# Phase-one block sums of the GNN layer: order of one-hots, PSUM accumulation and evacuation across PE and DVE

A Trainium2 kernel in raw Bass, reviewed for correctness before it was run.

## The reference

~~~python
import numpy as np
import jax
import jax.numpy as jnp
def _softmax(x, axis=-1):
    return jax.nn.softmax(x, axis=axis)
def _gelu(x):
    return jax.nn.gelu(x, approximate=True)
def _silu(x):
    return jax.nn.silu(x)
def _sigmoid(x):
    return jax.nn.sigmoid(x)
def _layernorm(x, axis=-1, eps=1e-05):
    m = jnp.mean(x, axis=axis, keepdims=True)
    v = jnp.var(x, axis=axis, keepdims=True)
    return (x - m) / jnp.sqrt(v + eps)
def _scatter_add(tgt, idx, src, axis=0):
    return tgt.at[idx].add(src)
def _segment_sum(src, seg, n):
    return jax.ops.segment_sum(src, seg, n)
kernel_name = 'mk_gnn_preln_d1_gnn_r32_bc9a25'
def setup_inputs(seed: int=0):
    np.random.seed(seed)
    _w = jnp.asarray
    def _rec_inputs():
        import jax
        import jax.numpy as jnp
        _gk = jax.random.key(seed)
        x = -0.0005121 + 1.001 * jax.random.normal(jax.random.fold_in(_gk, 1), (3125, 64), jnp.float32)
        _s = jax.random.randint(jax.random.fold_in(_gk, 2), (25000,), 0, 3125, jnp.int32)
        _d = jax.random.randint(jax.random.fold_in(_gk, 3), (25000,), 0, 3125, jnp.int32)
        _loop = jnp.arange(3125, dtype=jnp.int32)
        src = jnp.concatenate([_s, _d, _loop])
        dst = jnp.concatenate([_d, _s, _loop])
        _o = jnp.argsort(dst, stable=True)
        src = src[_o]
        dst = dst[_o]
        edge_attr_64 = 0.000189758 + 1.00013 * jax.random.normal(jax.random.fold_in(_gk, 12), (53125, 64), jnp.float32)
        return (x, src, dst, edge_attr_64)
    x, src, dst, edge_attr_64 = _rec_inputs()
    def _L0_gnn_setup():
        import jax, jax.numpy as jnp
        import numpy as np
        N_NODES = 50000
        N_EDGES = 25000
        IN_NODE = 64
        IN_EDGE = 64
        HIDDEN = 128
        OUT_NODE = 64
        def _linear_params(key, fan_in, fan_out):
            k1, k2 = jax.random.split(key)
            bound = 1.0 / np.sqrt(fan_in)
            W = jax.random.uniform(k1, (fan_out, fan_in), jnp.float32, -bound, bound)
            b = jax.random.uniform(k2, (fan_out,), jnp.float32, -bound, bound)
            return (W, b)
        key = jax.random.key(seed)
        ks = jax.random.split(key, 10)
        src_node_features = jax.random.normal(ks[0], (N_NODES, IN_NODE), jnp.float32)
        edge_index = jax.random.randint(ks[1], (2, N_EDGES), 0, N_NODES, dtype=jnp.int32).astype(jnp.int64)
        edge_attr = jax.random.normal(ks[2], (N_EDGES, IN_EDGE), jnp.float32)
        u = jax.random.normal(ks[3], (1, 16), jnp.float32)
        batch = jnp.zeros((N_NODES,), jnp.int64)
        W1a, b1a = _linear_params(ks[4], IN_NODE + IN_EDGE, HIDDEN)
        W1b, b1b = _linear_params(ks[5], HIDDEN, OUT_NODE)
        W2a, b2a = _linear_params(ks[6], IN_NODE + OUT_NODE, HIDDEN)
        W2b, b2b = _linear_params(ks[7], HIDDEN, OUT_NODE)
        Wr, br = _linear_params(ks[8], OUT_NODE + IN_NODE, OUT_NODE)
        return {'src_node_features': src_node_features, 'edge_index': edge_index, 'edge_attr': edge_attr, 'u': u, 'batch': batch, 'W1a': W1a, 'b1a': b1a, 'W1b': W1b, 'b1b': b1b, 'W2a': W2a, 'b2a': b2a, 'W2b': W2b, 'b2b': b2b, 'Wr': Wr, 'br': br}
    _L0_gnn_all = _L0_gnn_setup()
    _L0_gnn_in = {k: v for k, v in _L0_gnn_all.items() if k in ('u', 'W1a', 'b1a', 'W1b', 'b1b', 'W2a', 'b2a', 'W2b', 'b2b', 'Wr', 'br')}
    del _L0_gnn_all
    return {'x': x, 'src': src, 'dst': dst, 'edge_attr_64': edge_attr_64, 'L0_gnn_u': _L0_gnn_in['u'], 'L0_gnn_W1a': _L0_gnn_in['W1a'], 'L0_gnn_b1a': _L0_gnn_in['b1a'], 'L0_gnn_W1b': _L0_gnn_in['W1b'], 'L0_gnn_b1b': _L0_gnn_in['b1b'], 'L0_gnn_W2a': _L0_gnn_in['W2a'], 'L0_gnn_b2a': _L0_gnn_in['b2a'], 'L0_gnn_W2b': _L0_gnn_in['W2b'], 'L0_gnn_b2b': _L0_gnn_in['b2b'], 'L0_gnn_Wr': _L0_gnn_in['Wr'], 'L0_gnn_br': _L0_gnn_in['br']}
def reference(x, src, dst, edge_attr_64, L0_gnn_u, L0_gnn_W1a, L0_gnn_b1a, L0_gnn_W1b, L0_gnn_b1b, L0_gnn_W2a, L0_gnn_b2a, L0_gnn_W2b, L0_gnn_b2b, L0_gnn_Wr, L0_gnn_br):
    import jax
    import jax.numpy as jnp
    def _L0_gnn_ref(src_node_features, edge_index, edge_attr, u, batch, W1a, b1a, W1b, b1b, W2a, b2a, W2b, b2b, Wr, br):
        import jax, jax.numpy as jnp
        import numpy as np
        N_NODES = 50000
        N_EDGES = 25000
        IN_NODE = 64
        IN_EDGE = 64
        HIDDEN = 128
        OUT_NODE = 64
        def _linear_params(key, fan_in, fan_out):
            k1, k2 = jax.random.split(key)
            bound = 1.0 / np.sqrt(fan_in)
            W = jax.random.uniform(k1, (fan_out, fan_in), jnp.float32, -bound, bound)
            b = jax.random.uniform(k2, (fan_out,), jnp.float32, -bound, bound)
            return (W, b)
        n_nodes = src_node_features.shape[0]
        row, col = (edge_index[0], edge_index[1])
        msg = jnp.concatenate([src_node_features[col], edge_attr], axis=1)
        h = jax.nn.relu(msg @ W1a.T + b1a)
        h = h @ W1b.T + b1b
        sums = jax.ops.segment_sum(h, row, num_segments=n_nodes)
        counts = jax.ops.segment_sum(jnp.ones((h.shape[0],), h.dtype), row, num_segments=n_nodes)
        agg = sums / jnp.maximum(counts, 1.0)[:, None]
        z = jnp.concatenate([src_node_features, agg], axis=1)
        z = jax.nn.relu(z @ W2a.T + b2a)
        z = z @ W2b.T + b2b
        out = jnp.concatenate([z, src_node_features], axis=1) @ Wr.T + br
        return out
    edge_index = jnp.stack([src, dst])
    batch0 = jnp.zeros((3125,), jnp.int32)
    h = jnp.maximum(_layernorm(x, axis=-1), 0.0)
    x = x + _L0_gnn_ref(h, edge_index, edge_attr_64, L0_gnn_u, batch0, L0_gnn_W1a, L0_gnn_b1a, L0_gnn_W1b, L0_gnn_b1b, L0_gnn_W2a, L0_gnn_b2a, L0_gnn_W2b, L0_gnn_b2b, L0_gnn_Wr, L0_gnn_br)
    return x
_drawn_inputs = setup_inputs
def setup_inputs(seed=0):
    import zlib
    import numpy as np
    out = dict(_drawn_inputs(seed))
    spreads = {}
    factors = {'edge_attr_64': 8.0,
     'L0_gnn_W1a': 8.0,
     'L0_gnn_b1a': 31.231,
     'L0_gnn_W1b': 8.0,
     'L0_gnn_b1b': 60.644,
     'L0_gnn_b2a': 28.118,
     'L0_gnn_b2b': 11.325,
     'L0_gnn_br': 4.42}
    for name, (base, spread) in spreads.items():
        noise = np.random.default_rng([zlib.crc32(name.encode()), seed]).standard_normal(out[name].shape)
        drawn = base * np.exp(spread * noise) if base else spread * noise
        out[name] = jnp.asarray(drawn.astype(out[name].dtype))
    for name, factor in factors.items():
        out[name] = (out[name] * factor).astype(out[name].dtype)
    return out
~~~

## The kernel before

This version failed with a data race:

~~~text
PsumBankConflict: PSUM bank conflict (core 0): DVE READ(bank) and the earlier PE WRITE(bank) both use PSUM bank 6, partitions 0-31, and nothing orders them: the earlier instruction is PE instruction #999 and engine DVE is only synchronized with PE instructions through #986. Two engines may not access one 2048-byte PSUM bank within the same 32-partition quadrant at the same time, reads included and whether or not their bytes overlap (here partitions 0-124 on PE and 0-124 on DVE): the bank is one single-ported RAM per partition and the hardware does not arbitrate. On trn2 the NEFF runs to completion and NRT reports TRAINIUM_NC_ERROR_TYPE_PSUM_COLLISION (NRT_EXEC_COMPLETED_WITH_ERR, code 1004), a colliding read can return corrupted data and a colliding Activation or DVE write is mostly dropped; measured for every pairing of a PE write, an Activation read or write and a DVE read or write in one block, clean across quadrants and across banks. Order the two with a semaphore wait, or put them on different banks. (neuron-cc's scheduler fences such pairs, in a pass concourse does not run; Tile serializes the accesses to each PSUM bank.)
Prior Instruction I-2625 :  PE Matmult out=[dt.float32@bank_set+3265:[[4096, 125], [1, 193]]] in=[dt.bfloat16@rows_set+4850:[[10088, 128], [1, 193]], dt.bfloat16@oh2_set+3125:[[6500, 128], [1, 125]]] start_tensor_calc=False stop_tensor_calc=True tile_size=(128, 128) tile_position=(0, 0)  update:S[block_summed]++1
[cut]
~~~

Parts that the change does not touch are left out, as marked.

~~~python
import math
from contextlib import ExitStack
import concourse.bass as bass
from concourse import mybir
def gnn_layer(nc, x, src, dst, edge_attr, W1a, b1a, W1b, b1b, W2a, b2a, W2b, b2b, Wr, br, out):
    f32, i32, bf16 = mybir.dt.float32, mybir.dt.int32, mybir.dt.bfloat16
    ALU, ACT, AX = mybir.AluOpType, mybir.ActivationFunctionType, mybir.AxisListType
    N, D = x.shape
    E = src.shape[0]
    HID = W1a.shape[0]
    NB = 25
    BN = N // NB
    K = 8
    GE = 128 * K
    NG = (E + GE - 1) // GE
    NP = NG // 2
    PK = 2 * K
    LAST = E - (NG - 1) * GE
    LP, LR = LAST // K, LAST % K
    WS = 64
    NWIN = (N - 1) // WS + 1
    HC = (NWIN - 1) * WS + 128
    EPS = 1e-5
    MAGIC = 1.5 * 2 ** 23
    BIG = float(2 ** 18)
    P1 = 18
    BPP = 3
    def capacity(edges):
        mean = edges / NB
        return math.ceil((mean + BN + 4 * math.sqrt(mean)) / 128)
    C1 = capacity(P1 * 2 * GE - N * P1 // NP)
    C2 = capacity(E - P1 * 2 * GE - N * (NP - P1) // NP)
    FILL2 = -(-NB * C2 // (P1 - 1))
    SLOTS1 = NB * C1 * 128
    SLOTS = SLOTS1 + FILL2 * (P1 - 1) * 128
    RW = 3 * D + 2
    AW = 3 * D + 1
    NQ = NB + 1
    with ExitStack() as ctx:
        def sb(name, shape, dt=f32):
            return ctx.enter_context(nc.sbuf_tensor(name, shape, dt))
        def sem(name):
            return ctx.enter_context(nc.semaphore(name))
# ... lines 44 to 70 left out
        b2b_col = sb("b2b_col", [D, 1])
        zeros = sb("zeros", [128, max(C1, FILL2) * RW], bf16)
        xs = sb("xs", [BN, NB, D])
        h = sb("h", [BN, NB, D])
# ... lines 75 to 80 left out
        rest = sb("rest", [128, 2, 512])
        sums = sb("sums", [BN, NB, D + 1])
        part2 = sb("part2", [BN, 4, D])
        cnt = sb("cnt", [BN, 4, 4])
# ... lines 85 to 111 left out
        pay = sb("pay", [128, 2, K, RW], bf16)
        rows = sb("rows", [128, 4, C1, RW], bf16)
        oh2 = sb("oh2", [128, 4, C1, BN], bf16)
        slots_dram = nc.dram_tensor("slots_dram", (SLOTS, RW), bf16, kind="Internal").ap()
        proj_dram = nc.dram_tensor("proj_dram", (N, HID), f32, kind="Internal").ap()
# ... lines 117 to 132 left out
        bank = ctx.enter_context(nc.psum_tensor("bank", [128, 8, 512], f32))
        pT, pM, pR = bank[:, 0, :], bank[:, 1, :], bank[:, 2:4, :]
        pH = bank[:, 4:6, :]
        RANK = bank[:, 7, 0:NQ]
        def acc1(v):
            return bank[0:BN, 6, (v % 2) * AW:(v % 2) * AW + AW]
        def acc2(v):
            return bank[0:BN, 6 - v // 2, (v % 2) * AW:(v % 2) * AW + AW]
        def bucket_rows(a):
            return a.unsqueeze(2).to_broadcast((128, NQ, PK))
        PER_BANK = 7
# ... lines 144 to 146 left out
        names = dict(
# ... lines 148 to 152 left out
            T="edges_transposed", Te="edges_T_evacuated", Rb="rel_spread", oh="onehot_made", H="hidden_made", rl="hidden_relu",
            M="messages_made", hi="messages_high", r1="messages_rest", mid="messages_middle", payd="rows_ready", rc="row_counts",
            rk="ranks_made", rkr="ranks_read", rkd="ranks_moved_on", rkf="ranks_checked", oh2="sum_onehot_made", ag="block_summed",
            ae="block_sum_read", cat="mean_made", hc="h_beside_it", catT="cat_transposed", catE="cat_evacuated", z1="z1_made", z1e="z1_relu", z="z_made",
            ze="z_biased", o="out_made", oe="out_added", out="out_stored", flag="flag_set", gate="passed", pair="rank_step", batch="batch_step",
            again="mean_step")
        S = {k: sem(v) for k, v in names.items()}
# ... lines 160 to 163 left out
        L = {k: sem("slow_" + k) for k in s_names}
# ... lines 165 to 168 left out
        NODE = {k: S[k] for k in n_sem}
        NWT = 10
        PAIR_STEPS = 7
        MEAN_STEPS = 6
        BATCH_STEPS = 4 + MEAN_STEPS
        def edges_of(g):
            return edge_attr[bass.ds(g * GE, GE), :].rearrange("(p k) f -> p k f", k=K)
        def last_edges(sp, done):
            g0 = (NG - 1) * GE
            sp.dma_start(ea[0:LP, 1, :, :], edge_attr[g0:g0 + LP * K, :].rearrange("(p k) f -> p k f", k=K)).then_inc(done, 16)
            sp.dma_start(ea[LP:LP + 1, 1, 0:LR, :], edge_attr[g0 + LP * K:E, :].rearrange("(p k) f -> p k f", k=LR)).then_inc(done, 16)
        def region(ph, b, c):
            first = b * (c * 128) + (SLOTS1 if ph else 0)
            return slots_dram[bass.ds(first, c * 128), :].rearrange("(p t) w -> p t w", t=c)
        batches = [(4 * j, min(4, NB - 4 * j)) for j in range((NB + 3) // 4)]
        NJ = len(batches)
        block = ctx.enter_context(nc.Block())
        @block.sync
        def _(sp):
# ... lines 188 to 201 left out
            for b in range(NB):
                sp.dma_start(region(0, b, C1).rearrange("p t w -> p (t w)"), zeros[:, 0:C1 * RW]).then_inc(S["fill1"], 16)
            def load(g, u):
                sp.wait_ge(S["T"], g - 1)
# ... lines 206 to 208 left out
            with sp.Fori(1, P1) as i:
                load(i * 2 + 2, 0)
                first = (i - 1) * (FILL2 * 128) + SLOTS1
                sp.dma_start(slots_dram[bass.ds(first, FILL2 * 128), :].rearrange("(p t) w -> p (t w)", p=128),
                             zeros[:, 0:FILL2 * RW]).then_inc(S["fill2"], 16)
                load(i * 2 + 3, 1)
            for u in range(2):
                sp.wait_ge(s_sc[u], 16 * K * P1)
            def load_blocks(i, first):
                for v in range(BPP):
                    if not first:
                        sp.wait_ge(S["ag"], (i - P1) * BPP - BPP + v + 1)
                    sp.dma_start(rows[:, v, :, :], region(0, (i - P1) * BPP + v, C1)).then_inc(s_row[v], 16)
            load_blocks(P1, True)
            load(P1 * 2 + 2, 0)
            load(P1 * 2 + 3, 1)
            with sp.Fori(P1 + 1, NP - 2) as i:
                load(i * 2 + 2, 0)
                load_blocks(i, False)
                load(i * 2 + 3, 1)
            load(NG - 2, 0)
            load_blocks(NP - 2, False)
            sp.wait_ge(S["T"], NG - 2)
            last_edges(sp, s_ea[1])
            load_blocks(NP - 1, False)
            done = BPP * (NP - P1)
            for v in range(NB - done):
                sp.wait_ge(S["ag"], done - BPP + v + 1)
                sp.dma_start(rows[:, v, :, :], region(0, done + v, C1)).then_inc(s_row[v], 16)
            for u in range(2):
                sp.wait_ge(s_sc[u], 16 * K * NP)
            def load_batch(b0, n):
                for v in range(n):
                    sp.wait_ge(S["ag"], NB + b0 - 4 + v + 1 if not isinstance(b0, int) or b0 else NB)
                    sp.dma_start(rows[:, v, 0:C2, :], region(1, b0 + v, C2)).then_inc(s_row[v], 16)
            load_batch(0, 4)
            with sp.Fori(1, NJ - 1) as j:
# ... lines 246 to 252 left out
            with sp.If(is_bad > 0):
# ... lines 254 to 258 left out
                def slow_load(g, u):
                    sp.wait_ge(L["used"], g * K - K)
                    sp.dma_start(ea[:, u, :, :], edges_of(g)).then_inc(l_ea[u], 16)
                with sp.Fori(1, NP - 1) as i:
                    slow_load(i * 2, 0)
                    slow_load(i * 2 + 1, 1)
# ... lines 265 to 272 left out
        def _(pool):
            G = nc.gpsimd
# ... lines 275 to 294 left out
            count(bucket_row[:], [[1, NQ]], 0, 0)
            count(base[:, 0, :], [[C1 * 128, NQ]], -1, 0)
            count(base[:, 1, :], [[C2 * 128, NQ]], SLOTS1 - 1, 0)
            G.memset(pay[:], 0.0)
            G.memset(rel[:], 0.0)
# ... lines 300 to 303 left out
            def scatter(i, u):
                pool.wait_ge(S["payd"], i * 2 + u + 1)
                pool.sem_inc(S["gate"], 1)
                for k in range(K):
                    pool.indirect_dma_start(out=slots_dram[:, :], out_offset=bass.IndirectOffsetOnAxis(ap=pos_i[:, u, k:k + 1], axis=0),
                                            in_=pay[:, u, k, :], in_offset=None, bounds_check=SLOTS - 1, oob_is_err=False
                                            ).then_inc(s_sc[u], 16)
            pool.wait_ge(S["fill1"], 16 * NB)
# ... lines 312 to 314 left out
            pool.wait_ge(S["fill2"], 16 * (P1 - 1))
            with pool.Fori(P1, NP) as i:
                scatter(i, 0)
                scatter(i, 1)
            pool.wait_ge(S["flag"], 1)
            is_bad = pool.value_load(flag[0:1, 0:1], min_val=0, max_val=1)
            with pool.If(is_bad > 0):
# ... lines 322 to 325 left out
                with pool.Fori(0, NG) as g:
                    pool.wait_ge(L["stage"], g + 1)
                    pool.sem_inc(S["gate"], 1)
                    for k in range(K):
                        pool.indirect_dma_start(out=pg[:, k, :], out_offset=None, in_=proj_dram,
                                                in_offset=bass.IndirectOffsetOnAxis(ap=dst_now[:, k:k + 1], axis=0)
                                                ).then_inc(l_g[k], 16)
            pool.sem_inc(S["gate"], 1)
        @block.vector
        def _(dve):
            V = nc.vector
# ... lines 337 to 344 left out
            dve.wait_ge(S["x_in"], 16)
            link(V.tensor_reduce(stat[:, 0, :], xs[:], axis=AX.X, op=ALU.add))
            link(V.tensor_scalar(stat[:, 0, :], stat[:, 0, :], 1.0 / D, None, ALU.mult))
            link(V.tensor_tensor(xc[:], xs[:], stat[:, 0, :].unsqueeze(2).to_broadcast(bc), ALU.subtract))
            dve.wait_ge(S["sq"], 1)
            link(V.tensor_reduce(stat[:, 1, :], ot[:], axis=AX.X, op=ALU.add))
            link(V.tensor_scalar(stat[:, 1, :], stat[:, 1, :], 1.0 / D, EPS, ALU.mult, ALU.add))
            dve.wait_ge(S["floats"], 1)
            dstF = idx_f[:, 1, :]
            V.tensor_reduce(wstat[:, 0:1], dstF, axis=AX.X, op=ALU.min)
            link(V.tensor_reduce(wstat[:, 1:2], dstF, axis=AX.X, op=ALU.max))
            link(V.tensor_scalar(wstat[:, 2:3], wstat[:, 0:1], 1.0 / WS, 0.5 / WS - 0.5, ALU.mult, ALU.add))
            link(V.tensor_scalar(wstat[:, 2:3], wstat[:, 2:3], MAGIC, -MAGIC, ALU.add, ALU.add))
            link(V.tensor_scalar(wstat[:, 0:1], wstat[:, 2:3], float(WS), None, ALU.mult))
            link(V.tensor_tensor(wstat[:, 3:4], wstat[:, 1:2], wstat[:, 0:1], ALU.subtract))
            dve.wait_ge(S["const"], 1)
            V.tensor_scalar(rel[0:NG].rearrange("g r j p -> g p j r"), dstF.rearrange("g (p j r) -> g p j r", j=4, r=2),
                            wstat[:, 0:1], None, ALU.subtract).then_inc(S["wready"], 1)
            dve.wait_ge(S["sd"], 1)
            link(V.reciprocal(stat[:, 3, :], stat[:, 2, :]))
            link(V.tensor_tensor(xc[:], xc[:], stat[:, 3, :].unsqueeze(2).to_broadcast(bc), ALU.mult))
            V.tensor_scalar(h[:], xc[:], 0.0, None, ALU.max).then_inc(S["h"], 1)
            link(V.reciprocal(rec_mark[:], rec_mark[:]))
            V.memset(base[:, :, NB:NQ], BIG)
# ... lines 369 to 379 left out
            V.tensor_copy(win[:], bank[0:1, 3, 0:NG])
            link(V.tensor_reduce(bad[:, 0:1], bank[0:1, 3, 128:128 + NG], axis=AX.X, op=ALU.max))
            link(V.tensor_scalar(bad[:, 0:1], bad[:, 0:1], 127.5, None, ALU.is_gt))
            link(V.tensor_scalar(srcq[:], srcL[:], 1.0 / BN, 0.5 / BN - 0.5, ALU.mult, ALU.add))
            link(V.tensor_scalar(srcq[:], srcq[:], MAGIC, -MAGIC, ALU.add, ALU.add))
            V.tensor_scalar(limit[:, 0:2 * P1, :], srcq[:, 0:2 * P1, :], float(C1 * 128), C1 * 128 - 1.0, ALU.mult, ALU.add)
            V.tensor_scalar(limit[:, 2 * P1:NG, :], srcq[:, 2 * P1:NG, :], float(C2 * 128), SLOTS1 + C2 * 128 - 1.0, ALU.mult, ALU.add)
            link(V.scalar_tensor_tensor(mark[:], srcq[:], -float(BN), srcL[:], ALU.mult, ALU.add))
            V.tensor_scalar(mark[:], mark[:], 1.0, None, ALU.add).then_inc(S["setE"], 1)
            for j, (b0, n) in enumerate(batches):
                dve.wait_ge(S["hTt"], j + 1)
                V.tensor_copy(hT[:, b0 * BN:(b0 + n) * BN], bank[0:D, 4 + j % 4, 0:n * BN]).then_inc(S["hTe"], 1)
            dve.wait_ge(S["w_in"], 16 * NWT)
            V.tensor_tensor(xs[:], xs[:], br_all[0:BN, :].unsqueeze(1).to_broadcast(bc), ALU.add)
            for j in range((NWIN + 3) // 4):
                w0, n = 4 * j, min(4, NWIN - 4 * j)
                rj = rest[:, j % 2, 0:n * 128]
                view = rj.rearrange("p (w h) -> p w h", h=HID)
                dve.wait_ge(S["phi"], j + 1)
                V.tensor_tensor(view, bank[:, 4 + j % 4, 0:n * 128].rearrange("p (w h) -> p w h", h=HID),
                                pwin[:, w0:w0 + n, 0, :], ALU.subtract).then_inc(S["pr1"], 1)
                dve.wait_ge(S["pmid"], j + 1)
                V.tensor_tensor(pwin[:, w0:w0 + n, 2, :], view, pwin[:, w0:w0 + n, 1, :], ALU.subtract).then_inc(S["plo"], 1)
            def chain(i, of, per):
                n = [0]
                def step(ins):
                    n[0] += 1
                    ins.then_inc(of, 1)
                    dve.wait_ge(of, i * per + n[0])
                return step
            def onehot(g, u):
                dve.wait_ge(S["Rb"], g + 1)
                if not isinstance(g, int) or g >= 2:
                    dve.wait_ge(S["H"], (g - 1) * 2)
                V.tensor_scalar(oh[:, u, :, :], pR, place[:], None, ALU.is_equal).then_inc(S["oh"], 1)
            def ranks_a(i, step):
                if not isinstance(i, int) or i:
                    dve.wait_ge(S["payd"], i * 2)
                q = srcq[:, bass.ds(i * 2, 2), :].rearrange("p g k -> p (g k)")
                step(V.tensor_tensor(eq[:], q.unsqueeze(1).to_broadcast((128, NQ, PK)), bucket_rows(bucket_row[:]), ALU.is_equal))
                flat = "p b k -> p (b k)"
                step(V.tensor_tensor_scan(incl[:].rearrange(flat), restart[:].rearrange(flat), eq[:].rearrange(flat), 0.0,
                                          ALU.mult, ALU.add))
                if not isinstance(i, int) or i:
                    dve.wait_ge(S["rkd"], i)
                V.tensor_copy(rowcnt[:], incl[:, :, PK - 1]).then_inc(S["rc"], 1)
            def ranks_b(i, step):
                dve.wait_ge(S["rk"], i + 1)
                step(V.tensor_tensor(slot_t[:], incl[:], bucket_rows(RANK), ALU.add))
                step(V.tensor_tensor(slot_t[:], slot_t[:], eq[:], ALU.mult))
                step(V.tensor_reduce(pos[:, 0, :], slot_t[:].rearrange("p b k -> p k b"), axis=AX.X, op=ALU.add))
                lim = limit[:, bass.ds(i * 2, 2), :].rearrange("p g k -> p (g k)")
                step(V.tensor_tensor(pos[:, 1, :], pos[:, 0, :], lim, ALU.is_gt))
                step(V.scalar_tensor_tensor(pos[:, 2, :], pos[:, 1, :], BIG, pos[:, 0, :], ALU.mult, ALU.add))
            def payload(g, u):
                dve.wait_ge(S["hi"], g + 1)
                m = pM.rearrange("p (k f) -> p k f", f=D)
                V.tensor_tensor(r1[:, u, :, :], m, pay[:, u, :, 0:D], ALU.subtract).then_inc(S["r1"], 1)
                V.tensor_copy(pos_i[:, u, :], pos[:, 2, u * K:(u + 1) * K])
                V.tensor_copy(pay[:, u, :, 3 * D], mark[:, bass.ds(g, 1), :].rearrange("p g k -> p (g k)"))
                dve.wait_ge(S["mid"], g + 1)
                V.tensor_tensor(pay[:, u, :, 2 * D:3 * D], r1[:, u, :, :], pay[:, u, :, D:2 * D], ALU.subtract).then_inc(S["payd"], 1)
            def sum_onehot(n, v, use, c):
                dve.wait_ge(s_row[v], use * 16)
                V.tensor_tensor(oh2[:, v, 0:c, :], mark_row[:].unsqueeze(1).to_broadcast((128, c, BN)),
                                rows[:, v, 0:c, 3 * D:3 * D + 1].to_broadcast((128, c, BN)), ALU.is_equal).then_inc(S["oh2"], 1)
            def take_sum1(n, v):
                dve.wait_ge(S["ag"], n + 1)
                a = acc1(v)
                V.tensor_reduce(sums[:, bass.ds(n, 1), 0:D].rearrange("p a f -> p (a f)"),
                                a[:, 0:3 * D].rearrange("p (c f) -> p f c", c=3), axis=AX.X, op=ALU.add)
                V.tensor_copy(sums[:, bass.ds(n, 1), D], a[:, 3 * D:AW]).then_inc(S["ae"], 1)
            def pair(i, last=False, blocks=None):
                step = chain(i, S["pair"], PAIR_STEPS)
                ranks_a(i, step)
                onehot(i * 2 + 1, 1)
                ranks_b(i, step)
                payload(i * 2, 0)
                if blocks:
                    for v in range(BPP):
                        sum_onehot(None, v, i - (P1 - 1), C1)
                if not last:
                    onehot(i * 2 + 2, 0)
                payload(i * 2 + 1, 1)
                if blocks:
                    for v in range(BPP):
                        take_sum1((i - P1) * BPP + v, v)
            def check_ranks(ph, c):
                link(V.tensor_tensor(region_fill[:], RANK[0:1, :], base[:, ph, :], ALU.subtract))
                link(V.tensor_reduce(bad[:, 1 + ph:2 + ph], region_fill[:, 0:NB], axis=AX.X, op=ALU.max))
                link(V.tensor_scalar(bad[:, 1 + ph:2 + ph], bad[:, 1 + ph:2 + ph], c * 128 + 0.5, None, ALU.is_gt))
            onehot(0, 0)
            pair(0)
            with dve.Fori(1, P1) as i:
                pair(i)
            dve.wait_ge(S["rkd"], P1)
            check_ranks(0, C1)
            V.memset(bad[:, 3:4], 0.0).then_inc(S["rkf"], 1)
            with dve.Fori(P1, NP - 1) as i:
                pair(i, blocks=True)
            pair(NP - 1, last=True, blocks=True)
            n1 = BPP * (NP - P1)
            for v in range(NB - n1):
                sum_onehot(None, v, NP - P1 + 1, C1)
                take_sum1(n1 + v, v)
            dve.wait_ge(S["rkd"], NP)
            check_ranks(1, C2)
            uses = [NP - P1 + 1 if v < NB - n1 else NP - P1 if v < BPP else 0 for v in range(4)]
            assert NB - n1 <= BPP
            def batch_onehots(j, n):
                for v in range(n):
                    sum_onehot(None, v, j + (uses[v] + 1), C2)
            def take_sums2(j, n, step):
                b0 = j * 4
                for v0 in range(0, n, 2):
                    m = min(2, n - v0)
                    dve.wait_ge(S["ag"], b0 + NB + v0 + m)
                    a = bank[0:BN, 6 - v0 // 2, 0:m * AW].rearrange("p (v w) -> p v w", w=AW)
                    step(V.tensor_reduce(part2[:, v0:v0 + m, :], a[:, :, 0:3 * D].rearrange("p v (c f) -> p v f c", c=3), axis=AX.X, op=ALU.add))
                    d = sums[:, bass.ds(b0 + v0, m), :]
                    V.tensor_tensor(d[:, :, D], d[:, :, D], a[:, :, 3 * D], ALU.add)
                    step(V.tensor_tensor(d[:, :, 0:D], d[:, :, 0:D], part2[:, v0:v0 + m, :], ALU.add))
            def means(j, n, step, q):
                d = sums[:, bass.ds(j * 4, n), :]
                step(V.tensor_scalar(cnt[:, 0, 0:n], d[:, :, D], rec_mark[0:BN, :], MAGIC, ALU.mult, ALU.add))
                step(V.tensor_scalar(cnt[:, 1, 0:n], cnt[:, 0, 0:n], -MAGIC, None, ALU.add))
                step(V.tensor_scalar(cnt[:, 2, 0:n], cnt[:, 1, 0:n], 1.0, None, ALU.max))
                step(V.reciprocal(cnt[:, 3, 0:n], cnt[:, 2, 0:n]))
                s = (BN, n, D)
                step(V.tensor_tensor(biased[:, 0:n, :], b1b_all[0:BN, :].unsqueeze(1).to_broadcast(s),
                                     cnt[:, 1, 0:n].unsqueeze(2).to_broadcast(s), ALU.mult))
                step(V.tensor_tensor(biased[:, 0:n, :], biased[:, 0:n, :], d[:, :, 0:D], ALU.add))
                if not isinstance(j, int) or j:
                    dve.wait_ge(q["catT"], j)
                V.tensor_tensor(cat[:, 0:n, D:2 * D], biased[:, 0:n, :],
                                cnt[:, 3, 0:n].unsqueeze(2).to_broadcast(s), ALU.mult).then_inc(q["cat"], 1)
            def node(j, n, q):
                dve.wait_ge(q["catT"], j + 1)
                V.tensor_copy(catT[:, 0:n * BN], bank[:, 0, 0:n * BN]).then_inc(q["catE"], 1)
                dve.wait_ge(q["z"], j + 1)
                V.tensor_scalar(zT[:, 0:n * BN], bank[0:D, 2, 0:n * BN], b2b_col[:], None, ALU.add).then_inc(q["ze"], 1)
                dve.wait_ge(q["o"], j + 1)
                V.tensor_tensor(ot[:, bass.ds(j * 4, n), :], bank[0:BN, 3, 0:n * D].rearrange("p (v f) -> p v f", f=D),
                                xs[:, bass.ds(j * 4, n), :], ALU.add).then_inc(q["oe"], 1)
            def batch(j, n):
                step = chain(j, S["batch"], BATCH_STEPS)
                batch_onehots(j, n)
                take_sums2(j, n, step)
                means(j, n, step, NODE)
            batch(0, 4)
            with dve.Fori(1, NJ - 1) as j:
                batch(j, 4)
                node(j - 1, 4, NODE)
            batch(NJ - 1, batches[-1][1])
            node(NJ - 2, 4, NODE)
            node(NJ - 1, batches[-1][1], NODE)
            link(V.tensor_reduce(bad[:, 3:4], bad[:, 0:3], axis=AX.X, op=ALU.max))
            V.tensor_copy(flag[:], bad[:, 3:4]).then_inc(S["flag"], 1)
            dve.wait_ge(S["flag"], 1)
            is_bad = dve.value_load(flag[0:1, 0:1], min_val=0, max_val=1)
            with dve.If(is_bad > 0):
# ... lines 541 to 549 left out
                def group(g, first):
                    if not first:
                        for k in range(K):
                            dve.wait_ge(l_g[k], g * 16)
                    V.tensor_copy(dst_now, dstL[:, bass.ds(g, 1), :].rearrange("p a k -> p (a k)")).then_inc(L["stage"], 1)
                    for k in range(K):
                        dve.wait_ge(L["eT"], g * K + k + 1)
# ... lines 557 to 559 left out
                        V.tensor_scalar(s_onehot.rearrange("p b n -> p (b n)"), node_row,
                                        srcL[:, bass.ds(g, 1), k], None, ALU.is_equal)
                        V.tensor_copy(s_msg[:, D:D + 1], mark[:, bass.ds(g, 1), k])
                        dve.wait_ge(L["M"], g * K + k + 1)
                        V.tensor_copy(s_msg[:, 0:D], bank[:, 2, 0:D]).then_inc(L["Me"], 1)
# ... lines 565 to 568 left out
                for b in range(NB):
                    last = V.tensor_copy(sums[:, b, :], slow_acc(b))
                last.then_inc(L["Me"], 1)
                dve.wait_ge(L["Me"], NG * K + 1)
# ... lines 573 to 577 left out
        def _(act):
            A = nc.scalar
# ... lines 580 to 612 left out
            group(1, 1, 0, True, False)
            with act.Fori(1, NP - 1) as i:
                group(i * 2, 0, i, False, False)
                group(i * 2 + 1, 1, i, False, False)
            group(NG - 2, 0, NP - 1, False, False)
            group(NG - 1, 1, NP - 1, False, True)
            def take_h(j, n, q):
                if not isinstance(j, int) or j:
                    act.wait_ge(q["catT"], j)
                A.copy(cat[:, 0:n, 0:D], h[:, bass.ds(j * 4, n), :]).then_inc(q["hc"], 1)
            def node(j, n, q):
                act.wait_ge(q["z1"], j + 1)
# ... lines 625 to 644 left out
        def _(pe):
            T = nc.tensor
            pe.wait_ge(S["w_in"], 16 * NWT)
            pe.wait_ge(S["id"], 2)
            I = ident
# ... lines 650 to 681 left out
            def spread(g, u, load_count):
# ... lines 683 to 686 left out
                for j in range(4):
                    last = T.transpose(pT[:, j * 128:(j + 1) * 128], ea[:, u, 2 * j:2 * j + 2, :].rearrange("p k f -> p (k f)"), I[:])
                last.then_inc(S["T"], 1)
                if not isinstance(g, int) or g >= 1:
                    pe.wait_ge(S["oh"], g)
                for par in range(2):
                    last = T.matmul(pR[:, par, :], ident_b[:, bass.ds(g, 1)].to_broadcast((128, 128)),
                                    rel[:, par, :, :].rearrange("p j e -> p (j e)"), start=True, stop=True)
                last.then_inc(S["Rb"], 1)
            def group(g, u, first, nxt, ranks):
                w = pe.value_load(win[0:1, bass.ds(g, 1)], min_val=0, max_val=NWIN - 1)
                if nxt is not None:
                    spread(g + 1, 1 - u, nxt)
                for par in range(2):
                    if par == 0:
                        pe.wait_ge(S["Te"], g + 1)
                        pe.wait_ge(S["oh"], g + 1)
                    if not first:
                        pe.wait_ge(S["rl"], g * 2 + par - 1)
                    T.matmul(pH[:, par, :], we2T[par * D:(par + 1) * D, :], eaT[par * D:(par + 1) * D, u, :], start=True, stop=False)
                    for c in range(3):
                        last = T.matmul(pH[:, par, :], pwin[:, bass.ds(w, 1), c, :].rearrange("p a h -> p (a h)"), oh[:, u, par, :],
                                        start=False, stop=(c == 2))
                    last.then_inc(S["H"], 1)
                if u == 0:
                    pe.wait_ge(S["rc"], ranks + 1)
                    T.matmul(RANK, below[:], rowcnt[:], start=False, stop=True, skip_group_check=True).then_inc(S["rk"], 1)
                else:
                    pe.wait_ge(S["pair"], ranks * PAIR_STEPS + 3)
                    T.matmul(RANK, not_below[:], rowcnt[:], start=False, stop=True, skip_group_check=True).then_inc(S["rkd"], 1)
                for par in range(2):
                    pe.wait_ge(S["rl"], g * 2 + par + 1)
                    if par == 0 and not first:
                        pe.wait_ge(S["r1"], g)
                    for j in range(4):
                        k = 2 * j + par
                        last = T.matmul(pM[:, k * D:(k + 1) * D], rT[:, par, j * 128:(j + 1) * 128], w1bT[:],
                                        start=(par == 0 and j == 0), stop=True, skip_group_check=True)
                    last.then_inc(S["M"], 1)
            def sum_block(n, v, c, acc, evacuated):
                pe.wait_ge(S["oh2"], n + 1)
                if evacuated is not None:
                    pe.wait_ge(S["ae"], evacuated)
                for t in range(c):
                    last = T.matmul(acc, oh2[:, v, t, :], rows[:, v, t, 0:AW], start=(t == 0), stop=(t == c - 1), skip_group_check=True)
                last.then_inc(S["ag"], 1)
            def pair(i, first=False, last=False, blocks=False, first_blocks=False):
                group(i * 2, 0, first, i * 16 + 16 if not last else 16 * (NP + 1), ranks=i)
                group(i * 2 + 1, 1, False, None if last else i * 16 + 32, ranks=i)
                if blocks:
                    for v in range(BPP):
                        n = (i - P1) * BPP + v
                        before = {0: n, 1: n - 2, 2: n - 1}[v]
                        if first_blocks:
                            before = {0: None, 1: None, 2: 1}[v]
                        sum_block(n, v, C1, acc1(v), before)
            def ranks_from(ph):
                T.matmul(RANK, ones_row[:], base[:, ph, :], start=True, stop=True, skip_group_check=True)
            pe.wait_ge(S["plo"], (NWIN + 3) // 4)
            ranks_from(0)
            spread(0, 0, 16)
            pair(0, first=True)
            with pe.Fori(1, P1) as i:
                pair(i)
            pe.wait_ge(S["rkf"], 1)
            ranks_from(1)
            pair(P1, blocks=True, first_blocks=True)
            with pe.Fori(P1 + 1, NP - 1) as i:
                pair(i, blocks=True)
            pair(NP - 1, last=True, blocks=True)
            n1 = BPP * (NP - P1)
            for v in range(NB - n1):
                sum_block(n1 + v, v, C1, acc1(v), n1)
            def node(j, n, q, b0):
                c = n * BN
                pe.wait_ge(q["cat"], j + 1)
                pe.wait_ge(q["hc"], j + 1)
                pe.sem_inc(S["gate"], 1)
                for v in range(n):
                    last = T.transpose(bank[:, 0, v * BN:(v + 1) * BN], cat[:, v, :], I[0:BN, 0:BN])
                last.then_inc(q["catT"], 1)
                pe.wait_ge(q["catE"], j + 1)
                T.matmul(bank[:, 1, 0:c], w2aT[:], catT[:, 0:c], start=True, stop=True).then_inc(q["z1"], 1)
                pe.wait_ge(q["z1e"], j + 1)
                T.matmul(bank[0:D, 2, 0:c], w2bT[:], z1T[:, 0:c], start=True, stop=True).then_inc(q["z"], 1)
                pe.wait_ge(q["ze"], j + 1)
                for v in range(n):
                    T.matmul(bank[0:BN, 3, v * D:(v + 1) * D], zT[:, v * BN:(v + 1) * BN], wrzT[:], start=(v == 0), stop=False, skip_group_check=True)
                    last = T.matmul(bank[0:BN, 3, v * D:(v + 1) * D], catT[0:D, v * BN:(v + 1) * BN], wrhT[:], start=False, stop=True, skip_group_check=True)
                last.then_inc(q["o"], 1)
            def batch(j, n):
                for v in range(n):
                    if v == 0:
                        if isinstance(j, int) and j == 0:
                            pe.wait_ge(S["ae"], NB)
                        else:
                            pe.wait_ge(S["batch"], j * BATCH_STEPS - MEAN_STEPS)
                    sum_block(j * 4 + NB + v, v, C2, acc2(v), None)
            batch(0, 4)
            with pe.Fori(1, NJ - 1) as j:
                batch(j, 4)
                node(j - 1, 4, NODE, (j - 1) * 4)
            batch(NJ - 1, batches[-1][1])
            node(NJ - 2, 4, NODE, (NJ - 2) * 4)
            node(NJ - 1, batches[-1][1], NODE, (NJ - 1) * 4)
            pe.wait_ge(S["flag"], 1)
            is_bad = pe.value_load(flag[0:1, 0:1], min_val=0, max_val=1)
            with pe.If(is_bad > 0):
                for k in range(K):
                    last = T.transpose(bank[:, 0, k * NG:(k + 1) * NG], idx_f[:, 1, :].rearrange("g (p k) -> g k p", k=K)[:, k, :], I[0:NG, 0:NG])
                last.then_inc(L["dT"], 1)
                pe.wait_ge(L["dTe"], 1)
                for b in range(NB):
                    if b >= 2:
                        pe.wait_ge(L["pje"], b - 1)
                    T.matmul(bank[0:BN, b % 2, 0:HID], hT[:, b * BN:(b + 1) * BN], w1aT[0:D, :], start=True, stop=True).then_inc(L["pj"], 1)
                pe.wait_ge(L["pje"], NB)
                def slow_group(g, u, loads, first):
                    pe.wait_ge(l_ea[u], loads)
                    pe.sem_inc(S["gate"], 1)
                    for k in range(K):
                        t = g * K + k
                        T.transpose(bank[0:D, 0, 0:128], ea[:, u, k, :], I[:]).then_inc(L["eT"], 1)
                        pe.wait_ge(l_g[k], g * 16 + 16)
                        T.matmul(bank[:, 1, 0:128], pg[:, k, :], I[:], start=True, stop=False)
                        pe.wait_ge(L["eTe"], t + 1)
                        T.matmul(bank[:, 1, 0:128], we2T[0:D, :], s_eaT, start=False, stop=True).then_inc(L["H"], 1)
                        pe.wait_ge(L["r"], t + 1)
                        T.matmul(bank[:, 2, 0:D], s_rT, w1bT[:], start=True, stop=True).then_inc(L["M"], 1)
                        pe.wait_ge(L["Me"], t + 1)
                        for b in range(NB):
                            last = T.matmul(slow_acc(b), s_onehot[:, b, :], s_msg[:], start=(first and k == 0 and b % PER_BANK == 0),
                                            stop=False, skip_group_check=True)
                        last.then_inc(L["used"], 1)
                slow_group(0, 0, 16, True)
                slow_group(1, 1, 16, False)
                with pe.Fori(1, NP - 1) as i:
                    slow_group(i * 2, 0, i * 16 + 16, False)
                    slow_group(i * 2 + 1, 1, i * 16 + 16, False)
                slow_group(NG - 2, 0, 16 * NP, False)
                slow_group(NG - 1, 1, 16 * (NP + 1), False)
                for j, (b0, n) in enumerate(batches):
                    node(j, n, n_sem, b0)
            pe.sem_inc(S["gate"], 1)
_INS = ['x', 'src', 'dst', 'edge_attr_64'] + ['L0_gnn_' + w for w in ('W1a', 'b1a', 'W1b', 'b1b', 'W2a', 'b2a', 'W2b', 'b2b', 'Wr', 'br')]
def kernel(**inputs):
# ... lines 833 to 837 left out
    for name in _INS:
        a = np.ascontiguousarray(inputs[name])
        arrays[f"in_{name}"] = a
        args.append(nc.dram_tensor(f"in_{name}", a.shape, mybir.dt.from_np(a.dtype), kind="ExternalInput").ap())
    args.append(nc.dram_tensor("out_0", inputs['x'].shape, mybir.dt.float32, kind="ExternalOutput").ap())
# ... lines 843 to 846 left out
~~~

## The change

In pairs 18 to 25 the kernel sums bucketed message rows into 125-node blocks, three blocks per pair, with one-hot matmuls into PSUM bank 6. The change sums the first two blocks between the pair's two edge groups and the third after the second group. DVE then reads two finished accumulators in one `take_sums1` and later the single one, so PE and DVE take turns on the bank. The `ae` counts follow the new rhythm of two evacuations per pair.

~~~diff
--- before.py
+++ after.py
@@ -438,33 +438,34 @@
                 V.tensor_copy(pos_i[:, u, :], pos[:, 2, u * K:(u + 1) * K])
                 V.tensor_copy(pay[:, u, :, 3 * D], mark[:, bass.ds(g, 1), :].rearrange("p g k -> p (g k)"))
                 dve.wait_ge(S["mid"], g + 1)
                 V.tensor_tensor(pay[:, u, :, 2 * D:3 * D], r1[:, u, :, :], pay[:, u, :, D:2 * D], ALU.subtract).then_inc(S["payd"], 1)
-            def sum_onehot(n, v, use, c):
+            def sum_onehot(v, use, c):
                 dve.wait_ge(s_row[v], use * 16)
                 V.tensor_tensor(oh2[:, v, 0:c, :], mark_row[:].unsqueeze(1).to_broadcast((128, c, BN)),
                                 rows[:, v, 0:c, 3 * D:3 * D + 1].to_broadcast((128, c, BN)), ALU.is_equal).then_inc(S["oh2"], 1)
-            def take_sum1(n, v):
-                dve.wait_ge(S["ag"], n + 1)
-                a = acc1(v)
-                V.tensor_reduce(sums[:, bass.ds(n, 1), 0:D].rearrange("p a f -> p (a f)"),
-                                a[:, 0:3 * D].rearrange("p (c f) -> p f c", c=3), axis=AX.X, op=ALU.add)
-                V.tensor_copy(sums[:, bass.ds(n, 1), D], a[:, 3 * D:AW]).then_inc(S["ae"], 1)
+            def take_sums1(n, m):
+                dve.wait_ge(S["ag"], n + m)
+                a = bank[0:BN, 6, 0:m * AW].rearrange("p (v w) -> p v w", w=AW)
+                V.tensor_reduce(sums[:, bass.ds(n, m), 0:D], a[:, :, 0:3 * D].rearrange("p v (c f) -> p v f c", c=3), axis=AX.X, op=ALU.add)
+                V.tensor_copy(sums[:, bass.ds(n, m), D], a[:, :, 3 * D]).then_inc(S["ae"], 1)
             def pair(i, last=False, blocks=None):
                 step = chain(i, S["pair"], PAIR_STEPS)
                 ranks_a(i, step)
                 onehot(i * 2 + 1, 1)
+                if blocks:
+                    sum_onehot(0, i - (P1 - 1), C1)
+                    sum_onehot(1, i - (P1 - 1), C1)
                 ranks_b(i, step)
                 payload(i * 2, 0)
                 if blocks:
-                    for v in range(BPP):
-                        sum_onehot(None, v, i - (P1 - 1), C1)
+                    take_sums1((i - P1) * BPP, 2)
+                    sum_onehot(2, i - (P1 - 1), C1)
                 if not last:
                     onehot(i * 2 + 2, 0)
                 payload(i * 2 + 1, 1)
                 if blocks:
-                    for v in range(BPP):
-                        take_sum1((i - P1) * BPP + v, v)
+                    take_sums1((i - P1) * BPP + 2, 1)
             def check_ranks(ph, c):
                 link(V.tensor_tensor(region_fill[:], RANK[0:1, :], base[:, ph, :], ALU.subtract))
                 link(V.tensor_reduce(bad[:, 1 + ph:2 + ph], region_fill[:, 0:NB], axis=AX.X, op=ALU.max))
                 link(V.tensor_scalar(bad[:, 1 + ph:2 + ph], bad[:, 1 + ph:2 + ph], c * 128 + 0.5, None, ALU.is_gt))
@@ -479,17 +480,17 @@
                 pair(i, blocks=True)
             pair(NP - 1, last=True, blocks=True)
             n1 = BPP * (NP - P1)
             for v in range(NB - n1):
-                sum_onehot(None, v, NP - P1 + 1, C1)
-                take_sum1(n1 + v, v)
+                sum_onehot(v, NP - P1 + 1, C1)
+                take_sums1(n1 + v, 1)
             dve.wait_ge(S["rkd"], NP)
             check_ranks(1, C2)
             uses = [NP - P1 + 1 if v < NB - n1 else NP - P1 if v < BPP else 0 for v in range(4)]
             assert NB - n1 <= BPP
             def batch_onehots(j, n):
                 for v in range(n):
-                    sum_onehot(None, v, j + (uses[v] + 1), C2)
+                    sum_onehot(v, j + (uses[v] + 1), C2)
             def take_sums2(j, n, step):
                 b0 = j * 4
                 for v0 in range(0, n, 2):
                     m = min(2, n - v0)
@@ -731,16 +732,15 @@
                     last = T.matmul(acc, oh2[:, v, t, :], rows[:, v, t, 0:AW], start=(t == 0), stop=(t == c - 1), skip_group_check=True)
                 last.then_inc(S["ag"], 1)
             def pair(i, first=False, last=False, blocks=False, first_blocks=False):
                 group(i * 2, 0, first, i * 16 + 16 if not last else 16 * (NP + 1), ranks=i)
+                n = (i - P1) * BPP
+                if blocks:
+                    sum_block(n, 0, C1, acc1(0), None if first_blocks else (i - P1) * 2)
+                    sum_block(n + 1, 1, C1, acc1(1), None)
                 group(i * 2 + 1, 1, False, None if last else i * 16 + 32, ranks=i)
                 if blocks:
-                    for v in range(BPP):
-                        n = (i - P1) * BPP + v
-                        before = {0: n, 1: n - 2, 2: n - 1}[v]
-                        if first_blocks:
-                            before = {0: None, 1: None, 2: 1}[v]
-                        sum_block(n, v, C1, acc1(v), before)
+                    sum_block(n + 2, 2, C1, acc1(0), (i - P1) * 2 + 1)
             def ranks_from(ph):
                 T.matmul(RANK, ones_row[:], base[:, ph, :], start=True, stop=True, skip_group_check=True)
             pe.wait_ge(S["plo"], (NWIN + 3) // 4)
             ranks_from(0)
@@ -755,9 +755,9 @@
                 pair(i, blocks=True)
             pair(NP - 1, last=True, blocks=True)
             n1 = BPP * (NP - P1)
             for v in range(NB - n1):
-                sum_block(n1 + v, v, C1, acc1(v), n1)
+                sum_block(n1 + v, v, C1, acc1(0), 2 * (NP - P1) + v)
             def node(j, n, q, b0):
                 c = n * BN
                 pe.wait_ge(q["cat"], j + 1)
                 pe.wait_ge(q["hc"], j + 1)
@@ -777,9 +777,9 @@
             def batch(j, n):
                 for v in range(n):
                     if v == 0:
                         if isinstance(j, int) and j == 0:
-                            pe.wait_ge(S["ae"], NB)
+                            pe.wait_ge(S["ae"], 2 * (NP - P1) + NB - BPP * (NP - P1))
                         else:
                             pe.wait_ge(S["batch"], j * BATCH_STEPS - MEAN_STEPS)
                     sum_block(j * 4 + NB + v, v, C2, acc2(v), None)
             batch(0, 4)
~~~

## The check

The check is the build for the chip, then a run in the instruction-level simulator with its race detector on. The run must end, and the outputs must be finite and agree with the reference within bounds. The ways it can end:

A. it passes
B. a data race: two accesses to the same memory (SBUF, PSUM or DRAM) that nothing orders, a PSUM bank conflict among them
C. a semaphore race: a wait that different increments can meet, or an increment or clear that is not ordered with a wait and can change what the wait sees
D. deadlock or hang: instructions wait on each other for ever, whether the build finds the cycle, the simulator stops, or the run times out
E. NaN or inf turns up in an output or on the way
F. wrong values: finite, but they differ from the reference by more than the check allows
G. a read of memory that was never written or still holds another tile's data, or an access out of bounds
H. the build refuses the kernel: no space, an operand or instruction that the hardware rules do not allow, or a check of the builder such as low-precision accumulation
I. the chip stops the program with an error

## The review, before the run

Constants: NB=25, NP=26, P1=18, BPP=3, AW=193, C1=13, C2=7. There are eight block pairs (i = 18..25), which cover 24 blocks and leave one.

**Bank 6, the earlier conflict.** In pair i, with n=3(i-18), PE writes `acc1(0)` and `acc1(1)`, columns 0..385. DVE reads both after `dve.wait_ge(S["ag"], n + m)` with m=2, so both blocks are complete. PE's next write to the bank is `sum_block(n + 2, 2, C1, acc1(0), (i - P1) * 2 + 1)`. DVE raises `ae` twice per pair, so that value means the two-block read is done.

DVE then reads one accumulator after ag ≥ n+3. The next pair's first block waits for `ae` ≥ 2(i-18), which is both reads of the previous pair. The block at v=1 needs no wait of its own, because it follows v=0 on PE. Between these points PE's group writes only banks 0–5 and 7. The `ae` increment sits on the `tensor_copy`, which follows the `tensor_reduce` on the in-order DVE.

**Tail and batches.** Block 24 waits for `2 * (NP - P1) + v` = 16 = 8·2. Its read makes `ae` 17. Batch 0 waits for 16+25-24 = 17. Batch sums use bank 6 for v=0,1 and bank 5 for v=2,3. `take_sums2` reads bank 6 only after both of its blocks finish, while PE writes bank 5. Later batches wait for 10j-6, which is the fourth step of batch j-1. Bank 5's last `pH` reader was ordered by `rl`.

**has_written.** `start` at v=1 clears the bank's bits (Trainium skill, "PSUM — Partial Sum Buffer"). Block v=0 has finished accumulating by then and its data stays. Safe.

**Deadlock.** DVE's `sum_onehot(0..1)` comes after `onehot(2i+1)`. It needs only row loads, which wait on the previous pair's `ag`. PE reaches those sums after group 2i, which needs nothing later from DVE.

Before DVE blocks on ag ≥ n+2, it has supplied oh2 = n+2 and `r1` = 2i+1. It has also supplied `pair` ≥ 7i+3 and oh = 2i+2. Group 2i+1 needs only those, ACT and SP's `load(2i+2)`. DVE's `onehot(2i+2)` needs Rb from that group. No cycle.

On SP, `load(2i+2)` precedes `load_blocks(i)`, and `load(2i+3)` needs only the spread in group 2i. In pair 18, `load_blocks(P1, True)` depends only on scatters of pairs 0–17. In pair 25, the loads wait for ag 19..21 from pair 24. Safe.

**rows and oh2 reuse.** Each reload of `rows[:, v]` waits for the `ag` of that slot's previous sum. `sum_onehot` waits for the reload, so the old `oh2[:, v]` has been read. The `oh2` count follows block order 0,1,2 per pair and then 24. `s_row[0]` reaches 9·16 for block 24, matching `NP - P1 + 1`. The `uses` list [9,8,8,0] still holds.

**Shapes.** The reduce input is [125,m,64,3] and the output is [125,m,64]; the count copy is [125,m] on both sides. `take_sums2` already uses this form. The largest loop offset with its width stays inside 25.

**sums.** DVE's writes reach `take_sums2` through `ae`, PE and `ag`. Safe.

**Numerics.** The same terms are added in the same three-way split; only the grouping of evacuations changed.

**Node stage.** Bank 0 is released by `catE`, bank 1 by `z1e` and bank 2 by `ze`. Bank 3 is released because the next `ze` follows this `oe` on DVE. Safe.

**Least trust.** `n = (i - P1) * BPP` is now formed in PE's `pair` even without blocks, so a negative loop expression exists for i = 1..17. Nothing uses it there, so it should not be lowered. A hidden wait on `ae` ≥ 25 in omitted lines would hang, but every visible wait was adjusted. The batch and node phases lie beyond the earlier stop, so that failing run says nothing about them.

A 87%, B 4%, C 1%, D 2%, E 1%, F 3%, G 0.5%, H 1%, I 0.5%.
Forecast: A.

## The result

The version passed the check.

## Why

**What the earlier run decides.** The failed matmul's output offset is 3265 = 6·512 + 193, which is `acc1(1)`. Its `rows` offset 4850 is 2522 + 12·194, slot 1, row group 12, so it is the last of the 13 matmuls (C1 = 13) of a v=1 block. DVE was ordered only through PE #986, and 999 − 986 = 13, so it was ordered up to the end of v=0 and no further.

That fits the old `take_sum1(n, 0)`, which waited only for `ag` ≥ n+1 and read columns 0..192 while PE filled columns 193..385 of the same bank. Disjoint columns do not help. The old code had the same opening between the read of v=1 and the writes of v=2, whose wait asked only for v=0's read.

**Bank 6 now.** In pair i, with n = 3(i−18), PE writes v=0 and v=1, and DVE reads only after `dve.wait_ge(S["ag"], n + m)` with m=2. PE then writes the third block after `(i - P1) * 2 + 1` counts of `ae`, so after that pair's first read. DVE reads it after `ag` ≥ n+3. The next pair's v=0 waits for `ae` ≥ 2(i'−18), so for both reads of the pair before. Each hand-over in either direction has a wait. Waiting for n+1 in the two-block read would have reopened the conflict.

**Counts of `ae`.** Eight pairs give 16. Block 24 waits for `2 * (NP - P1) + v` = 16, and its read makes 17. Batch 0 waits for 16 + 25 − 24 = 17. Had the old `NB` = 25 stayed, PE would have waited for a count that no line shown reaches.

**Order of the one-hots.** On DVE, `sum_onehot` for v=0 and v=1 stands before `onehot(i * 2 + 2, 0)`. On PE, the two sums stand before `group(i * 2 + 1, ...)`, which contains the `spread` that raises `Rb` for edge group 2i+2. Placed after that `onehot`, the two one-hots would wait on DVE for `Rb`, while PE stood earlier in its own order, at the first sum, waiting for `oh2`: a deadlock.

**Written bits.** The `start` of v=1 comes after v=0 has finished accumulating, so the cleared bits cost nothing. The start of the third block comes after both columns were read.

**Tail.** The batch phase alternates banks 6 and 5, and the next batch waits for step 4 of the one before, when both banks have been read. This part is unchanged except for the first wait and an unused argument dropped from `sum_onehot`.

**Not settled.** The slips above are not run. The pass does not show whether the `is_bad` branches were taken, so the slow path may be unexercised. The result gives no times, so the cost of alternating on the bank is unknown.

## On a chip

The simulator pass shows the bank 6 accesses ordered by semaphores on the path that ran; on a chip a missed order can end as a collision error or corrupted reads, as the tool message and the Trainium skill's "PSUM — Partial Sum Buffer" say. One place a chip run would still test is that `ae` sits only on the `tensor_copy` and stands for the `tensor_reduce` before it as well, which rests on the code and DVE's in-order queue. Nothing shown covers a run on a chip.

## The review in hindsight

The forecast was right. The step that decided it was following bank 6 as alternating turns: `ag` ≥ n+2 before the double read, `ae` ≥ 2(i−18)+1 before the third block, `ag` ≥ n+3 before the single read, `ae` ≥ 2(i−18) in the next pair. With the totals 16 and 17 this closed both the conflict and the changed waits. The check that group 2i, which PE runs before the two sums, needs nothing later from DVE closed the possible cycle on the `ag` ≥ n+2 wait; the check on group 2i+1 covered DVE's waits after it.

One small gap: the review did not decode the earlier message. Offset 3265 and the distance from #986 to #999 name block v=1 against the read of v=0, which would have shown directly which pair of accesses the new code had to order.

## What to carry to other kernels

When two accumulators share a PSUM bank and a 32-partition quadrant, order the engines by bank: a reader must wait until every block being written there is finished, and the next writer must wait until the reader is done, disjoint columns or not. When a change merges several evacuations into one, recount that semaphore over all trips and check every later wait on it, the waits of the following phase included. When work moves between two engines' program orders, check that the other engine can reach the increment each one waits for without needing anything the waiting engine supplies after that wait.
